# A change to a kernel

A Trainium2 kernel in raw Bass. Each change is traced through the code before it is run; then its result is given, and at the end why.

## The inputs

From the reference program:

~~~python
kernel_name = 'mk_xattn_seq_d1_seqx_r4_2646a0'
~~~

The reference program's inputs, by name, type and shape:

~~~text
x: float32 [2, 1024, 256]
ctx_1024: float32 [2, 77, 256]
L0_xattn_sa_wq: float32 [256, 256]
L0_xattn_sa_bq: float32 [256]
L0_xattn_sa_wk: float32 [256, 256]
L0_xattn_sa_bk: float32 [256]
L0_xattn_sa_wv: float32 [256, 256]
L0_xattn_sa_bv: float32 [256]
L0_xattn_sa_wo: float32 [256, 256]
L0_xattn_sa_bo: float32 [256]
L0_xattn_ca_wq: float32 [256, 256]
L0_xattn_ca_bq: float32 [256]
L0_xattn_ca_wk: float32 [256, 256]
L0_xattn_ca_bk: float32 [256]
L0_xattn_ca_wv: float32 [256, 256]
L0_xattn_ca_bv: float32 [256]
L0_xattn_ca_wo: float32 [256, 256]
L0_xattn_ca_bo: float32 [256]
L0_xattn_ln1_g: float32 [256]
L0_xattn_ln1_b: float32 [256]
L0_xattn_ln2_g: float32 [256]
L0_xattn_ln2_b: float32 [256]
L0_xattn_ln3_g: float32 [256]
L0_xattn_ln3_b: float32 [256]
L0_xattn_router_w: float32 [256, 8]
L0_xattn_router_b: float32 [8]
L0_xattn_e_w1: float32 [8, 256, 1024]
L0_xattn_e_b1: float32 [8, 1024]
L0_xattn_e_w2: float32 [8, 1024, 256]
L0_xattn_e_b2: float32 [8, 256]
~~~

## The kernel

This version passes the check below. Parts that the changes do not touch are left out, as marked.

~~~python
# ... lines 1 to 4 stand in the diff
B, S, D = 2, 1024, 256
SE = 77
H, HD = 16, 16
E, FF = 8, 1024
EPS = 1e-5
KC = D // P
FC = FF // P
T = B * S
NT = T // P
TB = S // P
HH = P // HD
QUAD = 4
QG = 512
NG = S // QG
BANK = 512
VW = 2 * HD
Q_PART = (0, 0, 1, 1, 0, 2)
K_PART = (0, 1, 0, 1, 2, 0)
# ... lines 23 to 28 stand in the diff
MORE = 11776
class Mark:
    def __init__(self, sem, value):
        self.sem, self.value = sem, value
class Engine:
    def __init__(self, sem):
        self.sem, self.count, self.queue, self.waited = sem, 0, [], {}
    def wait(self, *marks):
        for m in marks:
            if m is not None and self.waited.get(id(m.sem), 0) < m.value:
                self.waited[id(m.sem)] = m.value
                self.queue.append((lambda e, m=m: e.wait_ge(m.sem, m.value), None, 0))
    def do(self, call, *after):
        self.wait(*after)
        self.queue.append((call, None, 0))
    def mark(self, call, *after):
        self.wait(*after)
        self.count += 1
        self.queue.append((call, self.sem, 1))
        return Mark(self.sem, self.count)
    def dma(self, call, stream, *after):
        self.wait(*after)
        stream.count += 16
        self.queue.append((call, stream.sem, 16))
        return Mark(stream.sem, stream.count)
    def run(self, e):
        for call, sem, inc in self.queue:
            made = call(e)
            if sem is not None:
                made.then_inc(sem, inc)
class Stream:
    def __init__(self, sem):
        self.sem, self.count = sem, 0
class Ring:
    def __init__(self, buffers):
        self.buffers, self.free, self.at = buffers, [()] * len(buffers), -1
    def next(self):
        self.at = (self.at + 1) % len(self.buffers)
        free, self.free[self.at] = self.free[self.at], None
        assert free is not None, "a buffer is taken again before it was given back"
        return self.at, self.buffers[self.at], free
    def release(self, i, *marks):
        self.free[i] = marks
def interleave(main, side, end=0.9):
    done = 0
    for i, step in enumerate(main):
        step()
        while done < min(len(side), len(side) * (i + 1) // (end * len(main))):
            side[done]()
            done += 1
    for step in side[done:]:
        step()
def build(nc, x, ctx_in, par, wts, router_w, w1, b1, w2, b2, out):
# ... lines 82 to 84 left out
    with stack:
        def sb(name, shape, dt=f32):
            return stack.enter_context(nc.sbuf_tensor(name, shape, dt))
        n_sem = [0]
        def stream(name):
            n_sem[0] += 1
            return Stream(stack.enter_context(nc.semaphore(f"dma_{name}_{n_sem[0]}")))
        PE, ACTE, DVE, POOL, SP = (Engine(stack.enter_context(nc.semaphore(f"done_{n}")))
# ... lines 93 to 96 left out
        sums_d = nc.dram_tensor("sums_scratch", [T + P, D], f32, kind="Internal").ap()
        res = sb("residual", [P, NT, D])
        param = sb("param_rows", [P, NPARAM, D])
        ident = sb("ident", [P, P])
# ... lines 101 to 103 left out
        rbias = sb("router_bias", [P, E])
        rw = sb("router_w", [P, KC, E])
# ... lines 106 to 117 left out
        arena = sb("arena", [P, W_WORDS])
        more = sb("arena_more", [P, MORE])
        at = {"arena": 0, "more": 0}
        def cut(where, words):
            a = at[where]
            at[where] += words
            whole = arena if where == "arena" else more
            assert at[where] <= whole.shape[1], (where, at[where])
            return whole[:, a:a + words]
# ... lines 127 to 130 left out
        EW = KC * FF
        ka = [cut_bf("arena", HH * S).rearrange("p (h t) -> p h t", h=HH) for _ in range(2)]
# ... lines 133 to 137 left out
        kac = [cut_bf("arena", HH * 80).rearrange("p (h t) -> p h t", h=HH) for _ in range(2)]
        vac = [cut("arena", HH * VW).rearrange("p (h v) -> p h v", h=HH) for _ in range(2)]
        ctxT = cut("arena", B * KC * SE).rearrange("p (b c n) -> p b c n", b=B, c=KC)
        w_cross = [cut("arena", KC * D).rearrange("p (c n) -> p c n", c=KC) for _ in range(3)]
        assert at["arena"] <= W_WORDS - EW
        at["arena"] = W_WORDS - EW
        w_cross.append(cut("arena", KC * D).rearrange("p (c n) -> p c n", c=KC))
        ot = [cut("arena", QG) for _ in range(2)]
        ctxn = ot[0].rearrange("p (b n) -> p b n", b=B)
        onT = [cut("arena", D).rearrange("p (c n) -> p c n", c=KC) for _ in range(2)]
        xT = cut("more", KC * T // 2).rearrange("p (c n) -> p c n", c=KC)
# ... lines 149 to 155 stand in the diff
        bias12 = [cut("more", FF + D) for _ in range(3)]
        hid = [cut("more", FF) for _ in range(2)]
        act = [cut("more", FF) for _ in range(2)]
        hidT = [cut("more", FF).rearrange("p (c n) -> p c n", c=FC) for _ in range(1)]
        slot_y = [cut("more", D) for _ in range(2)]
        st2 = [stack.enter_context(nc.psum_tensor(f"score_pair{i}", [P, 2, BANK], f32)) for i in range(2)]
        o_ps = stack.enter_context(nc.psum_tensor("out_acc", [P, BANK], f32))
        work = [stack.enter_context(nc.psum_tensor(f"work{i}", [P, BANK], f32))[:, :] for i in range(3)]
        banks = Ring(work)
        pairs = Ring(st2)
        o_free = [()]
        s_x = [stream("x") for _ in range(B)]
        x_in = [SP.dma(lambda e, b=b: e.dma_start(res[:, b * TB:(b + 1) * TB, :],
# ... lines 169 to 180 left out
        for i, row in enumerate(par["rows"]):
            par_in = SP.dma(lambda e, i=i, row=row: e.dma_start(
                param[:, i, :], row.rearrange("(o n) -> o n", o=1).to_broadcast([P, D])), s_pr)
        par_in = SP.dma(lambda e: e.dma_start(
            rbias[:, :], par["rb"].rearrange("(o n) -> o n", o=1).to_broadcast([P, E])), s_pr)
        s_wc = stream("w_cross")
        for i in range(4):
            wc_in = ACTE.dma(lambda e, i=i: e.dma_start(w_cross[i], wts[4 + i].rearrange("(c p) n -> p c n", p=P)), s_wc)
        wc_in = ACTE.dma(lambda e: e.dma_start(rw[:, :, :], router_w.rearrange("(c p) n -> p c n", p=P)), s_wc)
        wc_in = ACTE.dma(lambda e: e.dma_start(ctxn[0:SE, :, :], ctx_in.rearrange("b s n -> s b n")), s_wc)
        c0 = DVE.mark(lambda e: e.memset(ident[:, :], 0.0))
        c1 = DVE.mark(lambda e: e.memset(mask_qk[:, :], 0.0))
        id_ok = POOL.mark(lambda e: e.affine_select(
            out=ident[:, :], in_=ident[:, :], compare_op=ALU.not_equal, fill=1.0, base=0,
            pattern=[[-1, P]], channel_multiplier=1), c0)
        mask_ok = POOL.mark(lambda e: e.affine_select(
            out=mask_qk[:, :], in_=mask_qk[:, :], compare_op=ALU.is_ge, fill=NEG, base=0,
            pattern=[[-1, P]], channel_multiplier=1), c1)
        idb_ok = DVE.mark(lambda e: e.tensor_copy(identb[:, :], ident[:, :]), id_ok)
# ... lines 200 to 212 stand in the diff
            PE.wait(ready, id_ok, *bfree)
            for c in range(KC):
                m = (PE.mark if c == KC - 1 else PE.do)(lambda e, c=c, bank=bank: e.transpose(
                    bank[:, c * P:(c + 1) * P], res[:, t, c * P:(c + 1) * P], ident[:, :]))
            src = bank[:, 0:D].rearrange("p (c n) -> p c n", c=KC)
            if evac is ACTE:
                done = ACTE.mark(lambda e: e.copy(dst, src), m, *free)
            else:
                done = DVE.mark(lambda e: e.tensor_copy(dst, src), m, *free)
            banks.release(i, done)
            return done
        def x_t_steps(b, ready, say):
            def step(t):
# ... lines 226 to 241 left out
        def project_steps(st, which, src, n_tok, src_ok, weights, w_ok):
            box = {}
            def make(n0):
# ... lines 245 to 248 left out
                i, bank, bfree = banks.next()
                PE.wait(w_ok, *bfree)
                for m in src_ok(n0, w):
                    PE.wait(m)
# ... lines 253 to 267 left out
            def split():
                fi, f, _ = box["f"]
# ... lines 270 to 281 left out
            def load():
                into = (st.qa, st.ka)[which]
                key = "qa" if which == 0 else ("kac" if st.cross else "ka")
                in_s = s_part.setdefault((key, st.slot), stream(f"{key}_in"))
                for g in range(NGR):
                    loaded = SP.dma(lambda e, g=g: e.dma_start(
                        into[g * HD:(g + 1) * HD, :, 0:n_tok],
                        parts_d[st.n, which, (Q_PART, K_PART)[which][g], :, 0:n_tok]
                        .rearrange("(h d) t -> d h t", d=HD)), in_s, box["stored"], *slot_free[key][st.slot])
# ... lines 291 to 297 stand in the diff
            def make(k0):
                i, bank, bfree = banks.next()
                nk = 1 if st.cross else 4
                rows = SE if st.cross else P
                PE.wait(w_ok, *bfree)
                for k in range(nk):
                    for mk in src_ok((k0 + k) * P, rows):
                        PE.wait(mk)
# ... lines 306 to 313 left out
                DVE.wait(m, par_in, *slot_free[key][st.slot])
# ... lines 315 to 321 left out
        def max_steps(st):
            box = {}
            def item(qb, c, w, h0, nh, diagonal):
                i, bank, bfree = banks.next()
                PE.wait(*st.q_ok, *st.k_ok, *bfree, mask_ok, idb_ok)
# ... lines 327 to 355 left out
            def lay(g):
                i, bank, bfree = banks.next()
                rows = bank[0:3 * HH, 0:QG // 2].bitcast(bf16)
                PE.wait(box["neg"], idb_ok, *bfree)
                for t in range(QG // P):
                    m = (PE.mark if t == QG // P - 1 else PE.do)(lambda e, t=t: e.transpose(
                        rows[:, t * P:(t + 1) * P],
                        negp[:, g * (QG // P) + t, :, :].rearrange("p k h -> p (k h)"), identb[:, :]))
                negp_free[g] = (m,)
                cols = slice(g * QG, (g + 1) * QG)
                m = ACTE.mark(lambda e: e.copy(mT[0:3 * HH, cols], rows), m, *mT_free[g])
                banks.release(i, m)
                s = s_part.setdefault(("negm", g), stream("negm_out"))
                stored = SP.dma(lambda e: e.dma_start(
                    negm_d[st.n].rearrange("k h t -> (k h) t")[:, cols], mT[0:3 * HH, cols]), s, m)
                mT_free[g] = (stored,)
                s2 = s_part.setdefault(("negm_in", st.slot, g), stream("negm_in"))
                st.m_ok[g] = (SP.dma(lambda e: e.dma_start(st.qa[R_S:R_M, :, cols], negm_d[st.n][:, :, cols]),
                                     s2, stored, *slot_free["qa"][st.slot]),)
            steps = []
# ... lines 376 to 381 stand in the diff
                    steps += [lambda qb=qb, h0=h0: item(qb, 0, SE, h0, HH // 2, False)
                              for h0 in range(0, HH, HH // 2)]
                    continue
                keys = (qb + 1) * P
                for c in range((keys + BANK - 1) // BANK):
                    w = min(BANK, keys - c * BANK)
                    nh = BANK // w
                    last = (c + 1) * BANK >= keys
                    steps += [lambda qb=qb, c=c, w=w, h0=h0, nh=nh, last=last: item(qb, c, w, h0, nh, last)
                              for h0 in range(0, HH, nh)]
            return steps + [lambda: gather(1), lambda: lay(1)]
        pt_ring, ot_ring = Ring(pt), Ring(ot)
        rs_ring = Ring([rsum[:, i] for i in range(2)])
        onat_ok = {}
        pt_done = [None]
        onat_free = [(), ()]
        def attend_steps(st):
            steps, pending, box = [], [], {}
            nkb = lambda g: 1 if st.cross else (g + 1) * (QG // P)
            def score(g, quad, kb, pair):
                rows = SE if st.cross else P
                skip = 0 if st.cross else max(0, kb * P - g * QG)
                w = QG - skip
                i, ps, free = pairs.next()
                PE.wait(*st.q_ok, *st.k_ok, *st.m_ok[g], *free)
# ... lines 407 to 422 left out
            def weigh(g, quad, kb):
                first, last = kb == 0, kb == nkb(g) - 1
                PE.wait(*st.va_ok, *(o_free[0] if first else ()))
                for pair in range(2):
                    pi, prob, x_ok, rows, skip, w = pending.pop(0)
                    PE.wait(x_ok)
                    for j in range(2):
                        c = pair * 2 + j
                        h = quad * QUAD + c
                        v = vac[st.slot][0:rows, h, :] if st.cross else va[st.slot][:, kb, h, :]
                        m = (PE.mark if j == 1 else PE.do)(lambda e, c=c, v=v, prob=prob, rows=rows, j=j, w=w, skip=skip: e.matmul(
                            o_ps[c * VW:(c + 1) * VW, skip:QG], v, prob[0:rows, j, 0:w], start=first, stop=last))
                    pt_ring.release(pi, m)
                box["pv"] = m
            def normalise(g, quad):
                oi, o, ofree = ot_ring.next()
                if (g + quad) % 2:
                    cp = ACTE.mark(lambda e: e.copy(o, o_ps[:, :]), box["pv"], *ofree)
                else:
                    cp = DVE.mark(lambda e: e.tensor_copy(o, o_ps[:, :]), box["pv"], *ofree)
                o_free[0] = (cp,)
                box[g, quad] = (oi, o, cp)
            def divide(g, quad):
                oi, o, cp = box[g, quad]
                i, bank, bfree = banks.next()
                PE.wait(cp, *bfree)
                for q in range(QG // P):
                    m = (PE.mark if q == QG // P - 1 else PE.do)(lambda e, q=q: e.transpose(
                        bank[:, q * P:(q + 1) * P], o[:, q * P:(q + 1) * P], ident[:, :]))
                ot_ring.release(oi, m)
                view = bank[:, :].rearrange("p (q c v) -> p q c v", q=QG // P, c=QUAD)
                ri, rs_, rfree = rs_ring.next()
                r = DVE.mark(lambda e: e.reciprocal(rs_, view[:, :, :, HD]), m, *rfree)
                col = st.hh * P + quad * QUAD * HD
                DVE.wait(r, *onat_free[st.b])
                for q in range(QG // P):
                    d = DVE.mark(lambda e, q=q: e.tensor_tensor(
                        onat[st.b][:, g * (QG // P) + q, col:col + QUAD * HD].rearrange("p (c d) -> p c d", c=QUAD),
                        view[:, q, :, 0:HD],
                        rs_[:, q, :].rearrange("p (c o) -> p c o", o=1).to_broadcast([P, QUAD, HD]), ALU.mult))
                banks.release(i, d)
# ... lines 464 to 484 stand in the diff
            m = DVE.mark(lambda e: e.bn_aggr(mv[:, t, :], stat[:, k, :]), m)
            stat_free[k] = (m,)
            return m
        def norm_scale(t0, n, ready):
            m = ACTE.mark(lambda e: e.activation(sdev[:, t0:t0 + n], mv[:, t0:t0 + n, 1], ACT.Sqrt,
                                                 bias=epsc[:, 0:1]), ready, const_ok)
            return DVE.mark(lambda e: e.reciprocal(rstd[:, t0:t0 + n], sdev[:, t0:t0 + n]), m)
        def norm_apply(t, scaled, g, b, dst=None):
            src = res[:, t, :]
            dst = src if dst is None else dst
            m = DVE.mark(lambda e: e.scalar_tensor_tensor(
                src, src, mv[:, t, 0:1], param[:, g, :], ALU.subtract, ALU.mult), scaled, par_in)
            return DVE.mark(lambda e: e.scalar_tensor_tensor(
# ... lines 498 to 507 stand in the diff
                    m = (PE.mark if c == KC - 1 else PE.do)(lambda e, c=c: e.transpose(
                        bank[:, c * P:(c + 1) * P], onat[b][:, t, c * P:(c + 1) * P], ident[:, :]))
                onat_free[b] = (m,)
# ... lines 511 to 516 stand in the diff
                    m = (PE.mark if c == KC - 1 else PE.do)(lambda e, c=c: e.matmul(
                        bank2[:, 0:D], o[:, c, :], w_o[:, c, :], start=(c == 0), stop=(c == KC - 1)))
                onT_ring.release(oi, m)
                s = DVE.mark(lambda e: e.tensor_tensor(res[:, tt, :], bank2[:, 0:D], res[:, tt, :], ALU.add), m, m_b)
                banks.release(i, s)
                box["s"] = norm_stats(tt, res[:, tt, :], s, t % 2)
            def scale():
# ... lines 524 to 530 stand in the diff
        def turn_steps(b, ready):
            say = [None] * TB
            xt_ok[b] = say
            def note():
                x_t_src_free[b] = tuple(say)
                x_t_free[0] = ()
            return x_t_steps(b, ready, say) + [note]
# ... lines 538 to 542 left out
        def qk_steps(st):
            src, ok = x_src(st)
            w, w_ok = (w_cross, wc_in) if st.cross else (w_self, w_in)
            ksrc, kok = ctx_src(st) if st.cross else (src, ok)
            return (project_steps(st, 1, ksrc, st.keys, kok, w[1], w_ok)
                    + project_steps(st, 0, src, S, ok, w[0], w_ok))
        def vl_steps(st):
            src, ok = ctx_src(st) if st.cross else x_src(st)
            w, w_ok, row = (w_cross, wc_in, C_BV) if st.cross else (w_self, w_in, A_BV)
            return [lambda: [load() for load in st.loads]] + v_steps(st, src, ok, w[2], w_ok, row)
        ctx_ok = []
        def ctx_steps():
            def step(b):
                i, bank, bfree = banks.next()
                PE.wait(wc_in, id_ok, *bfree)
                for c in range(KC):
                    m = (PE.mark if c == KC - 1 else PE.do)(lambda e, c=c: e.transpose(
                        bank[:, c * P:c * P + SE], ctxn[0:SE, b, c * P:(c + 1) * P], ident[0:SE, 0:SE]))
                d = DVE.mark(lambda e: e.tensor_copy(
                    ctxT[:, b, :, :], bank[:, 0:KC * P].rearrange("p (c n) -> p c n", c=KC)[:, :, 0:SE]), m)
                banks.release(i, d)
                ctx_ok.append(d)
                ot_ring.release(0, d)
            return [lambda b=b: step(b) for b in range(B)]
        stages = [Stage(n, n >= 4, (n // 2) % 2, n % 2) for n in range(8)]
        norm1 = [[None] * TB for _ in range(B)]
        norm2 = [[None] * TB for _ in range(B)]
        out1 = lambda b: project_out_steps(b, w_self[3], w_in, A_BO, G1, B1N, norm1[b])
        s_tok = stream("tokens")
        tokens_in = []
        def keep(b):
            for to in (tokens_d, sums_d):
                tokens_in[:] = [SP.dma(lambda e, to=to: e.dma_start(
                    to[b * S:(b + 1) * S, :].rearrange("(t p) n -> p t n", p=P),
                    res[:, b * TB:(b + 1) * TB, :]), s_tok, norm2[b][TB - 1])]
        out2 = lambda b: project_out_steps(b, w_cross[3], wc_in, C_BO, G2, B2N, norm2[b]) + [lambda: keep(b)]
        w1_v = w1.rearrange("e (c p) f -> p e c f", p=P)
# ... lines 580 to 637 stand in the diff
            words = n // 2 if dt is bf16 else n
            a = spare[0]
            spare[0] += words
            assert spare[0] <= MORE
            return more[:, a:a + words].bitcast(dt)
        NK = 2 * NT
        KINDS = 6
        spare[0] = 10240
        lg = table(NE).rearrange("p (t e) -> p t e", t=NT)
        top = table(NE).rearrange("p (t e) -> p t e", t=NT)
        topi = table(NE, u32).rearrange("p (t e) -> p t e", t=NT)
# ... lines 649 to 651 left out
        cmp_j = table(NSLOT * E)[0:1, :].rearrange("p (j e) -> p j e", j=NSLOT)
        spare[0] = 0
        hot_s = table(NK * P, bf16).rearrange("p (n s) -> p n s", n=NK)
        hot_j = table(NK * NSLOT).rearrange("p (n j) -> p n j", n=NK)
        val_j = table(NK * KINDS * NSLOT, bf16).rearrange("p (n k j) -> p n k j", n=NK, k=KINDS)
        iota_s = table(P)
        iota_jj = table(NSLOT)
        inv = table(KINDS * NSLOT).rearrange("p (k j) -> p k j", k=KINDS)
# ... lines 660 to 665 stand in the diff
        iota_e = sb("iota_e", [P, E])
        cnt = sb("tile_counts", [P, NT + 1, E])
        rank = sb("rank", [P, NT, E])
        tmp = sb("rank_tmp", [P, NT, E])
        ntot = sb("n_expert", [P, E])
        ntile = sb("tiles_expert", [P, E], i32)
        ntile_f = sb("tiles_expert_f", [P, E])
        tinc = sb("tiles_upto", [P, E])
        base = sb("slot_base", [P, E])
# ... lines 675 to 695 left out
        numbers(slot_no[:, :], [[0, 1]], T, 1)
        numbers(kinds[:, 0, :], [[0, 2], [1, NT]])
        numbers(kinds[:, 1, :], [[0, NK]], 0, 1)
        numbers(iota_s, [[1, P]], 0, 0, *router_free)
        io3 = numbers(iota_jj, [[1, NSLOT]])
        one_ok = POOL.mark(lambda e: e.memset(ones[:, :], 1.0))
        tri_ok = POOL.mark(lambda e: e.affine_select(
            out=tri[:, :], in_=ones[:, :], compare_op=ALU.is_gt, fill=0.0, base=0,
# ... lines 704 to 717 stand in the diff
                                               ALU.subtract), m)
        xm = ACTE.mark(lambda e: e.activation(ex_l[:, :, :], lg[:, :, :], ACT.Exp), m)
        xm = ACTE.mark(lambda e: e.activation(pr[:, :, :], pr[:, :, :], ACT.Exp))
        m = DVE.mark(lambda e: e.tensor_reduce(rs[:, :], ex_l[:, :, :], AX.X, ALU.add), xm)
        m = DVE.mark(lambda e: e.reciprocal(rs[:, :], rs[:, :]), m)
        m = DVE.mark(lambda e: e.tensor_tensor(
            pr[:, :, :], pr[:, :, :], bc(rs[:, :].rearrange("p (t o) -> p t o", o=1), [P, NT, 2]), ALU.mult), m)
        m = DVE.mark(lambda e: e.tensor_tensor(dw[:, :], pr[:, :, 1], pr[:, :, 0], ALU.subtract), m)
        xm = ACTE.mark(lambda e: e.activation(wgt[:, 1, :], dw[:, :], ACT.Exp), m)
# ... lines 727 to 729 left out
        m = DVE.mark(lambda e: e.tensor_copy(topf[:, :, :], topi[:, :, 0:2]), m2)
        for k in range(2):
            mo = DVE.mark(lambda e, k=k: e.tensor_tensor(
                oh[:, k, :, :], bc(iota_e[:, :].rearrange("p (o e) -> p o e", o=1), [P, NT, E]),
                bc(topf[:, :, k:k + 1], [P, NT, E]), ALU.is_equal), m, io1)
        both = DVE.mark(lambda e: e.tensor_tensor(tmp[:, :, :], oh[:, 0, :, :], oh[:, 1, :, :], ALU.add), mo)
        m = DVE.mark(lambda e: e.memset(cnt[:, 0, :], 0.0))
# ... lines 737 to 743 stand in the diff
        PE.do(lambda e: e.matmul(rbank[:, 0:NE], ones[:, :],
                                 cnt[:, 0:NT, :].rearrange("p t e -> p (t e)"), start=False, stop=True))
        pm_m = PE.mark(lambda e: e.matmul(rbank[:, NE:NE + E], ones[:, :], cnt[:, NT, :], start=True, stop=True))
        m = DVE.mark(lambda e: e.tensor_copy(rank[:, :, :], rbank[:, 0:NE].rearrange("p (t e) -> p t e", t=NT)), pm_m)
        m = DVE.mark(lambda e: e.tensor_scalar(ntot[:, :], rbank[:, NE:NE + E], float(P - 1), None, ALU.add), m)
        rank_read = m
# ... lines 750 to 753 left out
        for ex in range(1, E):
# ... lines 755 to 788 left out
        for k in range(5):
            on = POOL if k in (1, 3) else DVE
            vals = on.mark(lambda e, k=k: e.tensor_tensor(
                val_j[:, :, k, :], hot_j, bc(kinds[:, k, :].rearrange("p (n o) -> p n o", o=1), [P, NK, NSLOT]),
                ALU.mult), m, hj, io3)
# ... lines 794 to 800 stand in the diff
                ibank[:, 0:KINDS * NSLOT], hot_s[:, n, :], val_j[:, n, :, :].rearrange("p k j -> p (k j)"),
                start=(n == 0), stop=(n == NK - 1)))
        inv_m = DVE.mark(lambda e: e.tensor_copy(inv, ibank[:, 0:KINDS * NSLOT].rearrange("p (k j) -> p k j", k=KINDS)), m)
        m = DVE.mark(lambda e: e.scalar_tensor_tensor(ids[:, :], inv[:, 0, :], float(P), inv[:, 1, :],
                                                      ALU.mult, ALU.add), inv_m)
        rows_ok = DVE.mark(lambda e: e.tensor_copy(rows_in[:, :], ids[:, :]), m)
        m2 = DVE.mark(lambda e: e.tensor_scalar(dummy[:, :], inv[:, 5, :], -1.0, 1.0, ALU.mult, ALU.add), inv_m)
        m2 = DVE.mark(lambda e: e.scalar_tensor_tensor(ids[:, :], dummy[:, :], slot_no[:, 0:1], ids[:, :],
                                                       ALU.mult, ALU.add), m2, rows_ok, io3)
        m2 = DVE.mark(lambda e: e.tensor_copy(rows_out[:, :], ids[:, :]), m2)
# ... lines 811 to 817 stand in the diff
        ybanks = Ring([st2[0][:, 0, :], st2[0][:, 1, :]])
        ybanks.free = [pairs.free[0] + pairs.free[1]] * 2
        s_sx = [stream("slot_x") for _ in slot_x]
        s_b12 = [stream("bias") for _ in bias12]
        s_sy = [stream("slot_y") for _ in slot_y]
        more_free = (attention_done, cp, norm2[0][-1], norm2[1][-1], zeros_in, slots_ok, vals_last, vals_pool)
        tiles = [dict() for _ in range(NSLOT)]
        def load(j):
            t = tiles[j]
# ... lines 827 to 831 left out
            SP.wait(ej_ok, *more_free, *free)
# ... lines 833 to 839 left out
        def turn(j):
            t = tiles[j]
            i, bank, bfree = mbanks.next()
            PE.wait(t["x_in"], *bfree)
            for c in range(KC):
                m = (PE.mark if c == KC - 1 else PE.do)(lambda e, c=c: e.transpose(
                    bank[:, c * P:(c + 1) * P], t["x"][:, c * P:(c + 1) * P], ident[:, :]))
            sx_ring.release(t["xi"], m)
            t["xTi"], t["xT"], free = sxT_ring.next()
            t["xT_ok"] = ACTE.mark(lambda e: e.copy(
                t["xT"], bank[:, 0:D].rearrange("p (c n) -> p c n", c=KC)), m, *free)
            mbanks.release(i, t["xT_ok"])
        def up(j):
            t = tiles[j]
            PE.wait(t["xT_ok"], ej_ok, early_in, late_in, last_in)
            hi, hd, hfree = hid_ring.next()
            def first(e):
                t["ex_pe"] = e.value_load(ej[0:1, j:j + 1], min_val=0, max_val=E - 1)
            for n in range(FF // BANK):
                i, bank, bfree = mbanks.next()
                PE.wait(*bfree)
# ... lines 861 to 877 left out
        def turn_hidden(j):
# ... lines 879 to 881 left out
            PE.wait(t["act_ok"])
            for half in range(2):
                i, bank, bfree = mbanks.next()
                PE.wait(*bfree)
# ... lines 886 to 898 left out
        def down(j):
            t = tiles[j]
            hT = t["hT"]
            i, bank, bfree = ybanks.next()
            PE.wait(*bfree)
            for c in range(FC):
                PE.wait(t["h", c // 4])
# ... lines 906 to 922 left out
        DVE.wait(*more_free)
        ACTE.wait(*more_free)
# ... lines 925 to 962 left out
        SP.wait(last[-1])
        block = stack.enter_context(nc.Block())
        @block.tensor
        def _(e):
            PE.run(e)
        @block.scalar
        def _(e):
            ACTE.run(e)
        @block.vector
        def _(e):
            DVE.run(e)
        @block.gpsimd
        def _(e):
            POOL.run(e)
        @block.sync
# ... lines 978 to 984 stand in the diff
    arrays, ap = {}, {}
    for name, value in inputs.items():
        a = np.ascontiguousarray(value)
        arrays[f"in_{name}"] = a
        ap[name.removeprefix("L0_xattn_")] = nc.dram_tensor(
            f"in_{name}", a.shape, mybir.dt.from_np(a.dtype), kind="ExternalInput").ap()
    out = nc.dram_tensor("out_0", (B, S, D), mybir.dt.float32, kind="ExternalOutput").ap()
# ... lines 992 to 1001 left out
~~~

## The check

Each version is built for the chip and then run in the instruction-level simulator with its race detector on. The run must end, and the outputs must be finite and agree with the reference within bounds. A version can fail by a data race, a semaphore race, a deadlock, NaN or inf, wrong values, a read of memory that it has not written, or a refusal by the build. The simulator fills memory that was never written with NaN and refuses most reads of bytes that still belong to an earlier tile.

## Change 1, to the kernel above

~~~diff
--- before.py
+++ after.py
@@ -1,4 +1,5 @@
 from contextlib import ExitStack
+import numpy as np
 import concourse.bass as bass
 from concourse import mybir
 P = 128
@@ -23,6 +24,7 @@
 NGR = len(Q_PART)
 R_S = NGR * HD
 R_M = R_S + 3
+TWO_ONES = float(np.array([0x3F803F80], np.uint32).view(np.float32)[0])
 NEG = -1e30
 NSLOT = (2 * T + E * (P - 1)) // P
 NPARAM = 10
@@ -149,7 +151,7 @@
         onat = [cut("more", TB * D).rearrange("p (t n) -> p t n", t=TB) for _ in range(2)]
         part_sb = [[cut_bf("more", S) for _ in range(3)] for _ in range(2)]
         mT = cut_bf("more", S)
-        y_sb = [cut("more", D) for _ in range(2)]
+        zeros = cut("more", D)
         at["more"] = 0
         slot_x = [cut("more", D) for _ in range(3)]
         slot_xT = [cut("more", D).rearrange("p (c n) -> p c n", c=KC) for _ in range(2)]
@@ -200,13 +202,16 @@
         DVE.do(lambda e: e.memset(epsc[:, :], EPS))
         DVE.do(lambda e: e.memset(pm[:, 0:TB // 2, :, 1:2], NEG))
         for i in range(2):
-            DVE.do(lambda e, i=i: e.memset(ka[i][R_S:R_M, :, :], 1.0))
-            DVE.do(lambda e, i=i: e.memset(kac[i][R_S:R_M, :, 0:SE], 1.0))
+            mask_done = POOL.mark(lambda e, i=i: e.memset(kac[i][R_S:R_M, :, 0:SE], 1.0),
+                                  mask_ok if i == 0 else ones_ok)
+            ones_ok = POOL.mark(lambda e, i=i: e.memset(
+                ka[i][R_S:R_M, :, :].rearrange("p h t -> p (h t)").bitcast(f32), TWO_ONES), mask_done)
             DVE.do(lambda e, i=i: e.memset(vac[i][:, :, HD:VW], 1.0))
             const_ok = DVE.mark(lambda e, i=i: e.memset(va[i][:, :, :, HD:VW], 1.0))
-        zero_ok = POOL.mark(lambda e: e.memset(y_sb[0], 0.0))
+        zero_ok = POOL.mark(lambda e: e.memset(zeros, 0.0), ones_ok)
+        POOL.wait(zero_ok)
         s_z = stream("zero")
-        zeros_in = SP.dma(lambda e: e.dma_start(sums_d[T:T + P, :], y_sb[0]), s_z, zero_ok)
+        zeros_in = SP.dma(lambda e: e.dma_start(sums_d[T:T + P, :], zeros), s_z, zero_ok)
         x_t_free = [()]
         def transpose_tile(t, ready, dst, free, evac):
             i, bank, bfree = banks.next()
@@ -291,7 +296,7 @@
                 if which == 0:
                     st.q_ok = (loaded,)
                 else:
-                    st.k_ok = (loaded, const_ok)
+                    st.k_ok = (loaded, ones_ok)
             st.loads.append(load)
             return [lambda n0=n0: make(n0) for n0 in range(0, n_tok, BANK)] + [split]
         def v_steps(st, src, src_ok, weights, w_ok, row):
@@ -376,6 +381,7 @@
             for qb in range(TB):
                 if qb == TB // NG:
                     steps.append(lambda: gather(0))
+                    st.second_max_at = len(steps) + 1
                 if qb == TB // NG + 1:
                     steps.append(lambda: lay(0))
                 if st.cross:
@@ -464,21 +470,25 @@
                 rs_ring.release(ri, d)
                 onat_ok[st.b] = d
             order = [(g, quad, kb) for g in range(NG) for quad in range(HH // QUAD) for kb in range(nkb(g))]
-            late = []
-            for n, (g, quad, kb) in enumerate(order):
+            late, divisions = [], []
+            for g, quad, kb in order:
+                if (g, quad, kb) == (1, 0, 0):
+                    st.second_group_at = len(steps)
                 steps.append(lambda g=g, quad=quad, kb=kb: score(g, quad, kb, 0))
                 steps.append(lambda g=g, quad=quad, kb=kb: score(g, quad, kb, 1))
-                steps += late
-                late = [lambda g=g, quad=quad, kb=kb: weigh(g, quad, kb)]
+                steps += divisions + late
+                late, divisions = [lambda g=g, quad=quad, kb=kb: weigh(g, quad, kb)], late[1:] and [
+                    lambda gq=ended: divide(*gq)]
                 if kb == nkb(g) - 1:
-                    late += [lambda g=g, quad=quad: normalise(g, quad), lambda g=g, quad=quad: divide(g, quad)]
-            steps += late
+                    ended = (g, quad)
+                    late.append(lambda g=g, quad=quad: normalise(g, quad))
+            steps += divisions + late + [lambda: divide(*ended)]
             def close():
                 slot_free["qa"][st.slot] = (box["pv"],)
                 for k in (("kac", "vac") if st.cross else ("ka", "va")):
                     slot_free[k][st.slot] = (box["pv"],)
             return steps + [close]
-        onT_ring, y_ring = Ring(onT), Ring(y_sb)
+        onT_ring = Ring(onT)
         stat_free = [(), ()]
         def norm_stats(t, src, ready, k):
             m = DVE.mark(lambda e: e.bn_stats(stat[:, k, :], src), ready, *stat_free[k])
@@ -498,10 +508,7 @@
                 dst, src, rstd[:, t:t + 1], param[:, b, :], ALU.mult, ALU.add), m)
         def project_out_steps(b, w_o, w_ok, bo, g, bn, say):
             box = {}
-            def tile(t):
-                tt = b * TB + t
-                m_b = POOL.mark(lambda e: e.tensor_tensor(res[:, tt, :], res[:, tt, :], param[:, bo, :], ALU.add),
-                                par_in, *x_t_src_free[b])
+            def turn(t):
                 i, bank, bfree = banks.next()
                 PE.wait(onat_ok[b], *bfree)
                 for c in range(KC):
@@ -511,6 +518,12 @@
                 oi, o, ofree = onT_ring.next()
                 cp = ACTE.mark(lambda e: e.copy(o, bank[:, 0:D].rearrange("p (c n) -> p c n", c=KC)), m, *ofree)
                 banks.release(i, cp)
+                box[t] = (oi, o, cp)
+            def tile(t):
+                tt = b * TB + t
+                m_b = POOL.mark(lambda e: e.tensor_tensor(res[:, tt, :], res[:, tt, :], param[:, bo, :], ALU.add),
+                                par_in, *x_t_src_free[b])
+                oi, o, cp = box[t]
                 i, bank2, bfree = banks.next()
                 PE.wait(cp, w_ok, *bfree)
                 for c in range(KC):
@@ -524,7 +537,12 @@
                 box["r"] = norm_scale(b * TB, TB, box["s"])
             def apply(t):
                 say[t] = norm_apply(b * TB + t, box["r"], g, bn)
-            return ([lambda t=t: tile(t) for t in range(TB)] + [scale]
+            tiles = [lambda: turn(0)]
+            for t in range(TB):
+                if t + 1 < TB:
+                    tiles.append(lambda t=t: turn(t + 1))
+                tiles.append(lambda t=t: tile(t))
+            return (tiles + [scale]
                     + [lambda t=t: apply(t) for t in range(TB)])
         x_t_src_free = {}
         xt_ok = {}
@@ -580,58 +598,6 @@
         w2_v = w2.rearrange("e (c p) n -> p e c n", p=P)
         w1_s = w1_sb.rearrange("p (e c f) -> p e c f", e=E, c=KC)
         w2_s = w2_sb.rearrange("p (e c n) -> p e c n", e=E, c=FC)
-        for s in (turn_steps(0, [x_in[0]] * TB) + qk_steps(stages[0]) + vl_steps(stages[0])
-                  + qk_steps(stages[1]) + ctx_steps() + max_steps(stages[0])):
-            s()
-        interleave(attend_steps(stages[0]), vl_steps(stages[1]) + turn_steps(1, [x_in[1]] * TB)
-                   + qk_steps(stages[2]) + max_steps(stages[1]))
-        interleave(attend_steps(stages[1]), vl_steps(stages[2]) + qk_steps(stages[3]) + max_steps(stages[2]))
-        interleave(attend_steps(stages[2]), vl_steps(stages[3]) + out1(0) + turn_steps(0, norm1[0])
-                   + qk_steps(stages[4]) + max_steps(stages[3]))
-        interleave(attend_steps(stages[3]), vl_steps(stages[4]) + qk_steps(stages[5]) + max_steps(stages[4]))
-        interleave(attend_steps(stages[4]), vl_steps(stages[5]) + out1(1) + max_steps(stages[5])
-                   + turn_steps(1, norm1[1]) + qk_steps(stages[6]))
-        self_done = Mark(PE.sem, PE.count)
-        s_e = stream("w1_early")
-        early = 2 * (HH * S // 2 + TB * HH * VW) // EW + 1
-        for ex in range(early):
-            early_in = SP.dma(lambda e, ex=ex: e.dma_start(w1_s[:, ex], w1_v[:, ex]), s_e, self_done)
-        interleave(attend_steps(stages[5]), vl_steps(stages[6]) + qk_steps(stages[7]) + max_steps(stages[6]))
-        interleave(attend_steps(stages[6]), vl_steps(stages[7]) + max_steps(stages[7]) + out2(0))
-        for s in attend_steps(stages[7]):
-            s()
-        attend_done = (Mark(PE.sem, PE.count), pt_done[0])
-        s_l = stream("w_late")
-        for ex in range(early, E):
-            late_in = SP.dma(lambda e, ex=ex: e.dma_start(w1_s[:, ex], w1_v[:, ex]), s_l, *attend_done)
-        for ex in range(E - 1):
-            late_in = SP.dma(lambda e, ex=ex: e.dma_start(w2_s[:, ex], w2_v[:, ex]), s_l, *attend_done)
-        for s in out2(1):
-            s()
-        x2_ring = onT_ring
-        i_l, logit_ps, lfree = banks.next()
-        tbanks = Ring([b for b in work if b is not logit_ps])
-        tbanks.free = [banks.free[work.index(b)] for b in tbanks.buffers]
-        for t in range(NT):
-            i, bank, bfree = tbanks.next()
-            PE.wait(norm2[t // TB][t % TB], *bfree)
-            for c in range(KC):
-                m = (PE.mark if c == KC - 1 else PE.do)(lambda e, c=c, bank=bank, t=t: e.transpose(
-                    bank[:, c * P:(c + 1) * P], res[:, t, c * P:(c + 1) * P], ident[:, :]))
-            xi, xt, xfree = x2_ring.next()
-            cp = ACTE.mark(lambda e, xt=xt, bank=bank: e.copy(xt, bank[:, 0:D].rearrange("p (c n) -> p c n", c=KC)),
-                           m, *xfree)
-            tbanks.release(i, cp)
-            PE.wait(cp, wc_in, *lfree)
-            for c in range(KC):
-                m = (PE.mark if c == KC - 1 else PE.do)(lambda e, c=c, xt=xt, t=t: e.matmul(
-                    logit_ps[:, t * E:(t + 1) * E], xt[:, c, :], rw[:, c, :], start=(c == 0), stop=(c == KC - 1)))
-            x2_ring.release(xi, m)
-        logits_ok = m
-        last_kept = Mark(DVE.sem, DVE.count)
-        attention_done = m
-        s_last = stream("w_last")
-        last_in = SP.dma(lambda e: e.dma_start(w2_s[:, E - 1], w2_v[:, E - 1]), s_last, attention_done, cp)
         NE = NT * E
         spare = [0]
         def table(n, dt=f32):
@@ -660,6 +626,84 @@
         assert spare[0] <= 10240
         pr = sb("top_prob", [P, NT, 2])
         topf = sb("top_index_f", [P, NT, 2])
+        logits = []
+        def router_steps(b):
+            box = {}
+            def turn(t):
+                i, bank, bfree = banks.next()
+                PE.wait(norm2[b][t], *bfree)
+                for c in range(KC):
+                    m = (PE.mark if c == KC - 1 else PE.do)(lambda e, c=c: e.transpose(
+                        bank[:, c * P:(c + 1) * P], res[:, b * TB + t, c * P:(c + 1) * P], ident[:, :]))
+                xi, xt, xfree = onT_ring.next()
+                cp = ACTE.mark(lambda e: e.copy(xt, bank[:, 0:D].rearrange("p (c n) -> p c n", c=KC)), m, *xfree)
+                banks.release(i, cp)
+                box[t] = (xi, xt, cp)
+            def multiply(t):
+                xi, xt, cp = box[t]
+                i, bank, bfree = banks.next()
+                PE.wait(cp, wc_in, *bfree)
+                for c in range(KC):
+                    m = (PE.mark if c == KC - 1 else PE.do)(lambda e, c=c: e.matmul(
+                        bank[:, 0:E], xt[:, c, :], rw[:, c, :], start=(c == 0), stop=(c == KC - 1)))
+                onT_ring.release(xi, m)
+                tt = b * TB + t
+                m = DVE.mark(lambda e: e.tensor_tensor(lg[:, tt, :], bank[:, 0:E], rbias[:, :], ALU.add), m, par_in)
+                banks.release(i, m)
+                m = DVE.mark(lambda e: e.max(top[:, tt, :], lg[:, tt, :]), m)
+                logits[:] = [DVE.mark(lambda e: e.max_index(topi[:, tt, :], top[:, tt, :], lg[:, tt, :]), m)]
+            steps = [lambda: turn(0)]
+            for t in range(TB):
+                if t + 1 < TB:
+                    steps.append(lambda t=t: turn(t + 1))
+                steps.append(lambda t=t: multiply(t))
+            return steps
+        first_max = max_steps(stages[0])
+        cut_at = stages[0].second_max_at
+        for s in (turn_steps(0, [x_in[0]] * TB) + qk_steps(stages[0]) + vl_steps(stages[0])
+                  + qk_steps(stages[1]) + ctx_steps() + first_max[:cut_at + 1]):
+            s()
+        first = attend_steps(stages[0])
+        at_g1 = stages[0].second_group_at
+        interleave(first[:at_g1], first_max[cut_at + 1:], 1.0)
+        interleave(first[at_g1:], vl_steps(stages[1]) + turn_steps(1, [x_in[1]] * TB)
+                   + qk_steps(stages[2]) + max_steps(stages[1]))
+        interleave(attend_steps(stages[1]), vl_steps(stages[2]) + qk_steps(stages[3]) + max_steps(stages[2]))
+        interleave(attend_steps(stages[2]), vl_steps(stages[3]) + out1(0) + turn_steps(0, norm1[0])
+                   + qk_steps(stages[4]) + max_steps(stages[3]))
+        interleave(attend_steps(stages[3]), vl_steps(stages[4]) + qk_steps(stages[5]) + max_steps(stages[4]))
+        interleave(attend_steps(stages[4]), vl_steps(stages[5]) + out1(1) + max_steps(stages[5])
+                   + turn_steps(1, norm1[1]) + qk_steps(stages[6]))
+        self_done = Mark(PE.sem, PE.count)
+        s_e = stream("w1_early")
+        early = 2 * (HH * S // 2 + TB * HH * VW) // EW + 1
+        got_early = []
+        def early_load(ex):
+            got_early[:] = [SP.dma(lambda e: e.dma_start(w1_s[:, ex], w1_v[:, ex]), s_e, self_done)]
+        def spread(steps, loads):
+            n = max(1, len(steps) // (len(loads) + 1))
+            return [x for k, step in enumerate(steps)
+                    for x in ([step] + ([loads.pop(0)] if loads and k % n == n - 1 else []))] + loads
+        loads = [lambda ex=ex: early_load(ex) for ex in range(early)]
+        interleave(attend_steps(stages[5]), spread(
+            vl_steps(stages[6]) + qk_steps(stages[7]) + max_steps(stages[6]), loads[:early // 2]))
+        interleave(attend_steps(stages[6]), spread(
+            vl_steps(stages[7]) + max_steps(stages[7]) + out2(0), loads[early // 2:]))
+        interleave(attend_steps(stages[7]), router_steps(0), 1.0)
+        early_in = got_early[0]
+        attend_done = (Mark(PE.sem, PE.count), pt_done[0])
+        s_l = stream("w_late")
+        for ex in range(early, E):
+            late_in = SP.dma(lambda e, ex=ex: e.dma_start(w1_s[:, ex], w1_v[:, ex]), s_l, *attend_done)
+        for ex in range(E - 1):
+            late_in = SP.dma(lambda e, ex=ex: e.dma_start(w2_s[:, ex], w2_v[:, ex]), s_l, *attend_done)
+        for s in out2(1) + router_steps(1):
+            s()
+        attention_done = Mark(PE.sem, PE.count)
+        cp = Mark(ACTE.sem, ACTE.count)
+        last_kept = Mark(DVE.sem, DVE.count)
+        s_last = stream("w_last")
+        last_in = SP.dma(lambda e: e.dma_start(w2_s[:, E - 1], w2_v[:, E - 1]), s_last, attention_done, cp)
         rs = sb("prob_recip", [P, NT])
         dw = sb("weight_tmp", [P, NT])
         wgt = sb("combine", [P, 2, NT])
@@ -704,14 +748,7 @@
             pattern=[[1, P]], channel_multiplier=-1), one_ok)
         def bc(ap, shape):
             return ap.to_broadcast(shape)
-        m = DVE.mark(lambda e: e.tensor_tensor(
-            lg[:, :, :], logit_ps[:, 0:NE].rearrange("p (t e) -> p t e", t=NT),
-            bc(rbias[:, :].rearrange("p (o e) -> p o e", o=1), [P, NT, E]), ALU.add), logits_ok, par_in)
-        lg_ok = m
-        for t in range(NT):
-            m = DVE.mark(lambda e, t=t: e.max(top[:, t, :], lg[:, t, :]), lg_ok)
-        for t in range(NT):
-            m2 = DVE.mark(lambda e, t=t: e.max_index(topi[:, t, :], top[:, t, :], lg[:, t, :]), m)
+        m = m2 = logits[0]
         m = DVE.mark(lambda e: e.tensor_tensor(lg[:, :, :], lg[:, :, :], bc(top[:, :, 0:1], [P, NT, E]),
                                                ALU.subtract), m2)
         m = DVE.mark(lambda e: e.tensor_tensor(pr[:, :, :], top[:, :, 0:2], bc(top[:, :, 0:1], [P, NT, 2]),
@@ -737,7 +774,7 @@
         for t in range(NT):
             m = DVE.mark(lambda e, t=t: e.tensor_tensor(cnt[:, t + 1, :], cnt[:, t, :], tmp[:, t, :], ALU.add),
                          m, both)
-        i, rbank, rfree = tbanks.next()
+        ri_, rbank, rfree = banks.next()
         PE.wait(m, tri_ok, *rfree)
         PE.do(lambda e: e.matmul(rbank[:, 0:NE], tri[:, :], tmp[:, :, :].rearrange("p t e -> p (t e)"),
                                  start=True, stop=False))
@@ -794,7 +831,7 @@
             if on is POOL:
                 vals_pool = vals
         vals_last = ACTE.mark(lambda e: e.copy(val_j[:, :, 5, :], hot_j), hj)
-        i, ibank, ifree = tbanks.next()
+        i, ibank, ifree = banks.next()
         PE.wait(vals, vals_pool, vals_last, hs, *ifree)
         for n in range(NK):
             m = (PE.mark if n == NK - 1 else PE.do)(lambda e, n=n: e.matmul(
@@ -811,7 +848,7 @@
         m2 = DVE.mark(lambda e: e.tensor_tensor(w_slot[:, :], inv[:, 2, :], inv[:, 3, :], ALU.add), m2)
         slots_ok = DVE.mark(lambda e: e.tensor_tensor(w_slot[:, :], w_slot[:, :], inv[:, 4, :], ALU.add), m2)
         mbanks = Ring(work + [st2[1][:, 0, :], st2[1][:, 1, :], o_ps[:, :]])
-        mbanks.free = [(rank_read, logits_ok, lg_ok, inv_m)] * 3 + [pairs.free[0] + pairs.free[1]] * 2 + [o_free[0]]
+        mbanks.free = [(rank_read, inv_m)] * 3 + [pairs.free[0] + pairs.free[1]] * 2 + [o_free[0]]
         y_free_bank = st2[0]
         hid_ring, act_ring, hidT_ring = Ring(hid), Ring(act), Ring(hidT)
         sx_ring, sxT_ring, b12_ring, sy_ring = Ring(slot_x), Ring(slot_xT), Ring(bias12), Ring(slot_y)
@@ -978,7 +1015,6 @@
         def _(e):
             SP.run(e)
 def kernel(**inputs):
-    import numpy as np
     import concourse.bacc as bacc
     from concourse.bass_utils import run_bass_kernel_spmd
     nc = bacc.Bacc("TRN2", target_bir_lowering=False, num_devices=1)
~~~

### Trace

1. Hunks in order.
- `import numpy as np` moves to the file top, and `TWO_ONES` is the float whose bits are two bf16 ones.
- `y_sb` (2 x 256 words in `more`) becomes `zeros` (256 words).
- The memsets of the ones rows in `ka` and `kac` move from DVE to POOL, and `zeros` feeds `sums_d`.
- `st.k_ok` takes `ones_ok` instead of `const_ok`.
- `max_steps` sets `st.second_max_at`.
- `attend_steps` sets `st.second_group_at` and delays `divide`.
- `y_ring` goes. `project_out_steps` splits into `turn` and `tile`.
- The stage schedule moves below the tables. Stage 0's max steps are cut in two, and early `w1` loads are spread.
- `router_steps` replaces the logits bank, writing `lg`, `top`, `topi` per tile.
- `tbanks` becomes `banks`, and `mbanks.free` loses `logits_ok` and `lg_ok`.

2. Ones rows. Are the bytes right? `ka[i][R_S:R_M]` is partitions 96 to 98, 8*1024 bf16 each, merged to one row of 8192 bf16, or 4096 f32. Word 0x3F803F80 holds two bf16 values of 1.0. The destination is SBUF, which GpSimd may write. Order on POOL is kac0, ka0, kac1, ka1, each waiting on the previous mark, so the last `ones_ok` covers all four. `st.k_ok = (loaded, ones_ok)` carries it to PE. The loads cover only partitions 0 to 95. Closed by that tuple.

3. `zeros`. The first layout of `more` is `xT` 2048, `onat` 4096 (to 6144), `part_sb` 3072 (to 9216), `mT` 512 (to 9728), `zeros` 256 (to 9984). The old `y_sb[0]` began at the same 9728. The DMA waits `zero_ok`, and `more_free` still contains `zeros_in` for the later tile buffers. The printed part of the tables reaching up from 0 ends near 7441, below 9728. No overlap is introduced.

4. Early `lg` writes. `lg`, `top`, `topi` begin at word 10240. Do they strike a live buffer while attention 7 still runs? The first layout ends at 9984, so nothing there is alive. `slot_y` (10240 to 10752) comes later behind `more_free`, which holds `slots_ok`. The `lg` add, `max` and `max_index` each wait on the previous mark. This closes.

5. The cut of stage 0's max steps. `L` is the length of `steps` just after `gather(0)` is appended at qb = 4 (`TB // NG` = 8 // 2). So `gather(0)` is at index L-1, and `st.second_max_at = len(steps) + 1` gives L+1. Does `lay(0)` fall inside `first_max[:cut_at + 1]`, that is indices 0 to L+1?

The line `if qb == TB // NG + 1:` puts `lay(0)` at qb = 5, after all of qb 4's items. For qb 4, keys = 640. With c = 0, w = 512 and nh = 1, so there are 8 items. With c = 1, w = 128 and nh = 4, so there are 2. That is ten items, at L to L+9, and `lay(0)` is at L+10. The prefix holds only the first two of the ten items. `lay(0)` is therefore left to the second part.

6. What runs before it. `interleave(first[:at_g1], first_max[cut_at + 1:], 1.0)` calls `step()` of the main list before any side step. The side list starts with 8 items of qb 4, then `lay(0)` as its ninth entry. Its length is 8 + 1 + 12 (qb 5) + 16 (qb 6) + 16 (qb 7) + 2 = 55. The main list has 16 scores for g = 0, 7 `weigh`, 1 `normalise` and 1 `divide`, 25 in all. After main step i, about 55*(i+1)/25 side steps are done: 2, 4, 6, 8, 11. So `lay(0)` is created after main step 4, and five main steps, including at least four scores, are queued on PE ahead of it.

7. What those scores read. `score` says `PE.wait(*st.q_ok, *st.k_ok, *st.m_ok[g], *free)`. `st.m_ok[0]` is assigned only in `lay(0)`, by the DMA into `st.qa[R_S:R_M, :, cols]`. The wait is evaluated when the step runs, so at the first score it sees the initial value, whose definition is left out. The score matmul itself is also left out, but the wait on `m_ok` and the ones in `ka[R_S:R_M]` show that it contracts over rows 96 to 98 of `qa`.

Who else writes those rows? `load` writes `g * HD` groups 0 to 5, partitions 0 to 95. No printed line fills rows 96 to 98 of `qa`, and stage 0 is the first user of slot 0. So the first scores contract over three rows that were never written, which hold the simulator's NaN, and `ACT.Exp` style weights downstream would inherit it.

8. Is it instead a race with the later DMA? `lay(0)`'s transposes come after those scores on PE. The Trainium skill states that MATMULs complete in program order. ACT waits on the last transpose and the DMAs follow ACT. The fill is therefore ordered behind the early reads, so they are unordered with nothing and simply too early. A deadlock does not arise either, because every printed wait names a mark made earlier in program order.

9. Remaining places, briefly.
- `divisions`: after a quad's last `weigh`, `late` has two entries, so `late[1:]` is true on the following entry and `lambda gq=ended` binds that quad. The last is appended at the end. `ot_ring` has two buffers, and each is given back by its `divide` before the third `normalise`.
- `turn`/`tile`: `onT_ring` goes turn 0 (slot 0), turn 1 (slot 1), tile 0 gives slot 0 back, turn 2 takes it. The last tile gives back slot 1.
- Early loads: 2*(4096+2048)//2048 + 1 = 7, split 3 and 4, all waiting on `self_done`. `got_early[0]` is the last on the same stream.
- `mbanks.free`: `inv_m` follows the router's DVE chain, which started from `logits[0]`, so every logits bank has been read.

10. Weighing. The cut index misses `lay(0)` by nine steps, and that is fixed by the Python order, not by any schedule. The first scores of stage 0 will read rows 96 to 98 of `qa` before any write. The forecast is a read of unwritten memory. NaN appearing on the way is the nearest alternative naming, and a Python refusal is possible if the hidden initial `m_ok` cannot be unpacked.

Verdict before the run: it reads memory that it has not written, or goes out of bounds (chance of passing: 4 in 100).

### Result

The version read memory that it had not written, or went out of bounds.

~~~text
RuntimeError: Attempt to read data for sbuf tensor arena (id: 24) accessed memory that's partially uninitialized
~~~

## Trying a fix

Steps 5 to 7 found this: `second_max_at` is L+1 while `lay(0)` is at L+10. The message's tensor arena, "partially uninitialized", likely means rows 96 to 98 of `st.qa`. The index must be taken at `lay(0)`, so that `first_max[:cut_at + 1]` ends with it.

~~~diff
--- before.py
+++ after.py
@@ -382,6 +382,6 @@
                 if qb == TB // NG:
                     steps.append(lambda: gather(0))
-                    st.second_max_at = len(steps) + 1
                 if qb == TB // NG + 1:
+                    st.second_max_at = len(steps)
                     steps.append(lambda: lay(0))
                 if st.cross:
~~~

The prefix now ends with `lay(0)`, so `st.m_ok[0]` names its DMA before the first score is made. The other 12 + 16 + 16 + 2 = 46 steps, `lay(1)` among them, still run before `first[at_g1:]`. No buffer or space total changes. `lay(1)` fills other columns than the first group's. The risk is a second fault in the left-out lines of `score` or in the router's new schedule, which the early stop would have hidden. Chance of passing: 88 in 100.

The patched version passed the check.

The run confirms the order; the patched version was not run on a chip. The patch cures the fault. It gives up some overlap: all ten items of qb 4 now precede attention, where the cut had let eight run beside it. "The index must be taken at `lay(0)`" is too strong: `lay(0)` could instead move forward, anywhere behind `gather(0)`, to meet the cut. Naming rows 96 to 98 as the bytes read rested on left-out lines.

## Why change 1 failed

The deciding rule comes from the code: `*st.m_ok[g]` is unpacked when the Python step runs, so a mark is waited for only if it exists by then. Before the change, all of `max_steps(stages[0])` ran ahead of `attend_steps(stages[0])`, which protected the scores.

On a chip (not run) nothing would hold the early scores either: they would use stale rows in place of the maxima, giving wrong results.

The trace in hindsight. Steps 5 to 7 decided it, and they hold.

Step 7 rested on left-out lines for the score matmul's contraction and for the first value of `m_ok`. Of the second, the failing run shows that it could be unpacked: the program was built and ran as far as the read, so step 10's doubt falls away. Step 7's NaN downstream was never reached, since the simulator stopped at the read. The trace named no second fault, and the patched version showed none in the check.

To carry over. When a list of build steps is cut by an index so that part runs beside its consumer, count whether the step that publishes the consumer's mark lies before the cut, since a wait evaluated earlier queues nothing for it.
